# A change to a kernel

A Trainium2 kernel in raw Bass for eight cores. Each change is traced through the code before it is run; then its result is given, and at the end why.

## The inputs

From the reference program:

~~~python
kernel_name = 'mk_recurrent_d1_jaxref_2048_3717c6'
~~~

The reference program's inputs, by name, type and shape, before any split over the cores:

~~~text
L0_attn_x: float32 [4, 4096, 2048]
L0_attn_nu_log: float32 [256]
L0_attn_theta_log: float32 [256]
L0_attn_B_re: float32 [256, 2048]
L0_attn_B_im: float32 [256, 2048]
L0_attn_C_re: float32 [2048, 256]
L0_attn_C_im: float32 [2048, 256]
L0_attn_D: float32 [2048]
L0_ffn_w_router: float32 [2048]
L0_ffn_b_router: float32 []
L0_ffn_norm1_w: float32 [2048]
L0_ffn_wv: float32 [2048, 2048]
L0_ffn_bv: float32 [2048]
L0_ffn_wo: float32 [2048, 2048]
L0_ffn_norm2_w: float32 [2048]
L0_ffn_w_gate: float32 [2048, 5632]
L0_ffn_w_up: float32 [2048, 5632]
L0_ffn_w_down: float32 [5632, 2048]
~~~

## The kernel

This version passes the check below. Parts that the changes do not touch are left out, as marked.

~~~python
import numpy as np
import contextlib
import concourse.bass as bass
import concourse.mybir as mybir
from concourse.bass_utils import run_bass_kernel_spmd
F32 = mybir.dt.float32
BF16 = mybir.dt.bfloat16
U8 = mybir.dt.uint8
AL = mybir.AluOpType
AF = mybir.ActivationFunctionType
D = 2048
NK = 16
T = 2048
TS = 1024
NSUB = 2
FFC = 44
NG = 2
NR = 5
NWT = 32 + 2 * FFC + 3 * NK
L = 512
NCH = T // L
INV_D = float(np.float32(1.0 / D))
TWOPI = float(np.float32(2 * np.pi))
PI = float(np.pi)
C_NU, C_TH, C_MAG, C_COS, C_SIN = 0, 2, 4, 6, 8
C_S1, C_S2 = 10, 12
C_SW = 14
C_GR, C_GIM = 16, 18
C_BS = 20
C_T1, C_GAM = 24, 26
C_WR, C_WI = 28, 30
STARTS = [5, 8, 10, 12, 14, 16, 19, 21]
def stream_tile(w):
    if w < 64:
        return w % 32
    return 32 + (w - 64) % (NWT - 32)
def w_p3(s, e):
    return 32 * s + e
def w_p4(s, d):
    return 32 * s + NK + d
def w_p5(s, j):
    return 64 + (NWT - 32) * s + 2 * j
def w_p6(s, d):
    return 64 + (NWT - 32) * s + 2 * FFC + 3 * d
def unit_bank(u):
    return [0, 1, 2, 3, 6, 4, 5][u % 7] if u < 32 else (u - 32) % 6
def unit_ahead(u):
    return max(w for w in range(u) if unit_bank(w) == unit_bank(u))
DVE_CAST = [2, 5, 8, 11, 14]
NCA = NK - len(DVE_CAST)
def act_casts(k):
    return k + 1 - dve_casts(k)
def dve_casts(k):
    return len([t for t in DVE_CAST if t <= k])
def gu_pair(s, n):
    return n % 3 if s == 0 else (n + 2) % 4
def dn_bank(d):
    return 4 if d % 2 == 0 else 0
def xh_no(s, d):
    if s == 0:
        return d if d < 8 else None
    return None if 4 <= d < 10 else 8 + d if d < 4 else 2 + d
def hsq_no(s, d):
    return NK + NK * s + d
def st_tiles(e):
    return [] if e < 3 or e > 12 else [e - 3] if e < 7 else [2 * e - 10, 2 * e - 9]
NB_TILES = [0, 3, 3, 3, 4, 1, 2, 5, 3, 3, 5]
def nb_tiles(j):
    return range(sum(NB_TILES[:j]), sum(NB_TILES[:j + 1]))
R_START = 24
def u_units(c):
    return 2 * c
def build_nc():
    nc = bass.Bass("TRN2", target_bir_lowering=False)
    xT = nc.dram_tensor("xT", [D, T], F32, kind="ExternalInput")
    xNB = nc.dram_tensor("xNB", [D, T], F32, kind="ExternalInput")
    xTok = nc.dram_tensor("xTok", [TS, D], F32, kind="ExternalInput")
    xNBTok = nc.dram_tensor("xNBTok", [T, D], F32, kind="ExternalInput")
    wst = nc.dram_tensor("wst", [NWT, 128, 2048], F32, kind="ExternalInput")
    Bcat = nc.dram_tensor("Bcat", [128, NK * 512], F32, kind="ExternalInput")
    vparams = nc.dram_tensor("vparams", [128, 64], F32, kind="ExternalInput")
    router_w = nc.dram_tensor("router_w", [128, 16], F32, kind="ExternalInput")
    lru_in = nc.dram_tensor("lru_in", [128, 4], F32, kind="ExternalInput")
    brouter = nc.dram_tensor("brouter", [128, 1], F32, kind="ExternalInput")
    cmask = nc.dram_tensor("cmask", [128, 1], F32, kind="ExternalInput")
    out_d = nc.dram_tensor("out", [D, T], F32, kind="ExternalOutput")
    hsp = nc.dram_tensor("hspill", [D, T], F32)
    rowsp = nc.dram_tensor("rowspill", [3, TS], F32)
    nbrow = nc.dram_tensor("nbrow", [2 * NCH, L], F32)
    m_bc = nc.alloc_sbuf_tensor("m_bc", [128, T], F32)
    r_bc = nc.alloc_sbuf_tensor("r_bc", [128, T], F32)
    rr1_bc = nc.alloc_sbuf_tensor("rr1_bc", [128, T], F32)
    mask_bc = nc.alloc_sbuf_tensor("mask_bc", [128, T], U8)
    Hbf = nc.alloc_sbuf_tensor("Hbf", [128, 4 * T], BF16)
    vp = nc.alloc_sbuf_tensor("vp", [128, 64], F32)
    small = nc.alloc_sbuf_tensor("small", [128, 32], F32)
    ones_f = nc.alloc_sbuf_tensor("ones_f", [128, 128], F32)
    ones_bf = nc.alloc_sbuf_tensor("ones_bf", [128, 128], BF16)
    negones_bf = nc.alloc_sbuf_tensor("negones_bf", [128, 1], BF16)
    cmask_sb = nc.alloc_sbuf_tensor("cmask_sb", [128, 1], F32)
    br_sb = nc.alloc_sbuf_tensor("br_sb", [128, 1], F32)
    sw_sb = nc.alloc_sbuf_tensor("sw_sb", [128, 16], F32)
    tm = nc.alloc_sbuf_tensor("tm", [128, 80], F32)
    sw_t = nc.alloc_sbuf_tensor("sw_t", [128, 16], F32)
    arena = nc.alloc_sbuf_tensor("arena", [128, 164 * 256], F32)
    arena_bf = arena.ap().bitcast(BF16)
    def arF(off_kb, cols):
        return arena[:, off_kb * 256:off_kb * 256 + cols]
    def arB(off_kb, cols):
        return arena_bf[:, off_kb * 512:off_kb * 512 + cols]
    ps = [nc.alloc_psum_tensor("ps%d" % i, [128, 512], F32) for i in range(8)]
    x0 = [arF(4 * k, TS) for k in range(NK)]
    v_pl = [Hbf[:, e * TS:(e + 1) * TS] if e < 8 else arB(2 * e, TS) for e in range(NK)]
    h2_pl = [arB(32 + 2 * k, TS) for k in range(NK)]
    h1_pl = [arB(64 + 2 * k, TS) for k in range(NK)]
    ff_pl = [arB(2 * j if j < 16 else 96 + 2 * (j - 16) if j < 28 else 64 + 2 * (j - 28), TS)
             for j in range(FFC)]
    xl = [arF(o, TS) for o in (96, 100, 0, 4, 8, 12)]
    hr0 = [arF(104, TS), arF(108, TS)]
    accS = arF(104, TS)
    rowQ = arF(112, TS)
    xh = [arF(120 + 4 * i, TS) for i in range(4)]
    hsq = [arB(136, TS), arB(138, TS)]
    gx = [arF(136, 512), arF(138, 512)]
    t5 = [arF(140, 512), arF(142, 512)]
    ring = [arB(144 + 4 * i, 2048) for i in range(NR)]
    w1n = arB(109, 2 * NK)
    cpair, negc = tm[:, 16:18], tm[:, 0:NK]
    rms2 = [rr1_bc[:, s * TS:(s + 1) * TS] for s in range(NSUB)]
    hr1 = rr1_bc[:, 0:TS]
    tab = arF(112, 4 * L)
    Rre = [tab[:, 2 * g * L:(2 * g + 1) * L] for g in range(NG)]
    Rim = [tab[:, (2 * g + 1) * L:(2 * g + 2) * L] for g in range(NG)]
    tA, tB = arF(136, 256), arF(137, 256)
    bcat = arB(64, NK * 512)
    up_all = arF(80, 4 * L)
    upl = [up_all[:, i * L:(i + 1) * L] for i in range(4)]
    cpl = [arF(88 + 2 * i, L) for i in range(4)]
    pT = [rr1_bc[:, 0:L], rr1_bc[:, L:2 * L]]
    xc = [arB(120, NK * L), arB(96, NK * L)]
    nbt = [arF(24, 1024), arF(28, 1024)]
    nbst = arF(22, 12 * 32)
    nbtm = [tm[:, 8 * c:8 * c + 8] for c in range(NCH)]
    st1, mv1 = arF(104, 12 * NK), arF(108, 16)
    nbm, nbr = arF(136, L), arF(138, L)
    xc_buf = [0, 1, 0, 1, 0, 0, 0, 0]
    xc_use = [1, 1, 2, 2, 3, 4, 5, 6]
    es = contextlib.ExitStack()
    def sem(name):
        return es.enter_context(nc.semaphore(name))
    vp_in = sem("vp_in")
    small_in = sem("small_in")
    x0_in = [sem("x0_in%d" % i) for i in range(NK)]
    xl_in = [sem("xl_in%d" % i) for i in range(6)]
    rt_in = [sem("rt_in0"), sem("rt_in1")]
    xh_in = [sem("xh_in%d" % i) for i in range(4)]
    hr_in = [sem("hr_in0"), sem("hr_in1"), sem("hr_in2")]
    x6_in = [sem("x6_in0"), sem("x6_in1")]
    h6_in = [sem("h6_in0"), sem("h6_in1")]
# ... lines 160 to 189 left out
    rt_acc = sem("rt_acc")
    r_mm = sem("r_mm")
    mask_rdy = sem("mask_rdy")
    xl_sub = sem("xl_sub")
    h1_rdy = sem("h1_rdy")
    h1_dve = sem("h1_dve")
    p_mm = sem("p_mm")
    p_ev = sem("p_ev")
    v_rdy = sem("v_rdy")
    hsq_rdy = sem("hsq_rdy")
    hsq_mm = sem("hsq_mm")
    rms_dve = sem("rms_dve")
    rms_rdy = sem("rms_rdy")
    h2_tt = sem("h2_tt")
    h2_rdy = sem("h2_rdy")
    bs_mm = sem("bs_mm")
    bs_ev = sem("bs_ev")
    nbt_in = [sem("nbt_in0"), sem("nbt_in1")]
    nb_acc = sem("nb_acc")
    nrow_out = sem("nrow_out")
    nb_in = sem("nb_in")
    nb_free = sem("nb_free")
    u_mm = sem("u_mm")
    u_ev = sem("u_ev")
    nb_var = sem("nb_var")
    nb_root = sem("nb_root")
    h_made = sem("h_made")
    g_mm = sem("g_mm")
    up_mm = sem("up_mm")
    silu_rdy = sem("silu_rdy")
    ff_rdy = sem("ff_rdy")
    dn_mm = sem("dn_mm")
    ps_free = sem("ps_free")
    sel_rdy = sem("sel_rdy")
    g_rdy = sem("g_rdy")
    ep_done = sem("ep_done")
    def smc(c, w=1):
        return small[:, c:c + w]
    def o_tile(s, d):
        if xh_no(s, d) is None:
            return x0[d] if s == 0 else xl[(2 * NK + d - 4) % 6]
        return xh[xh_no(s, d) % 4]
    def spill_sem(s, d):
        if xh_no(s, d) is None:
            return (spilled_x0, 128) if s == 0 else (spilled_xl[d - 4], 16)
        return spilled[xh_no(s, d) % 4], 16 * (xh_no(s, d) // 4 + 1)
    def tensor(E):
        def weights(w):
            E.wait_ge(w_in[w % NR], 16 * (w // NR + 1))
            return ring[w % NR]
        def square_sum(n, bank, first, last):
            E.wait_ge(hsq_rdy, n + 1)
            for q in range(2):
                mm = E.matmul(ps[bank + q][:, :], ones_bf[:, :], hsq[n % 2][:, q * 512:(q + 1) * 512],
                              start=first, stop=last)
            mm.then_inc(hsq_mm, 1)
        def x_sum():
            E.wait_ge(acc_rdy, 1)
            for q in range(2):
                E.matmul(ps[6 + q][:, :], ones_f[:, :], accS[:, q * 512:(q + 1) * 512],
                         start=True, stop=True).then_inc(sm_mm, 1)
        def u_pair(c, pr):
            buf = xc[xc_buf[c]]
            E.wait_ge(u_ev, u_units(c) + pr)
            for i in range(2):
                for k in range(NK):
                    if i == 0 and k % 4 == 0:
                        E.wait_ge(xc_in[xc_buf[c]][k // 4], 16 * xc_use[c])
                    p = k * 512 + (pr + 2 * i) * 128
                    mm = E.matmul(ps[6 + i][:, :], bcat[:, p:p + 128], buf[:, k * L:(k + 1) * L],
                                  start=k == 0, stop=k == NK - 1)
            mm.then_inc(u_mm, 1)
        def b_sums():
            E.wait_ge(b_in, 16)
            for pl in range(4):
                for k in range(NK):
                    p = k * 512 + pl * 128
                    mm = E.matmul(ps[6][:, pl:pl + 1], bcat[:, p:p + 128], negones_bf[:, :],
                                  start=k == 0, stop=k == NK - 1)
            mm.then_inc(bs_mm, 1)
        def c_sum(e, wt):
            for k in range(NK):
                mm = E.matmul(ps[7][:, 2 * e:2 * e + 2], wt[:, k * 128:(k + 1) * 128], w1n[:, 2 * k:2 * k + 2],
                              start=k == 0, stop=k == NK - 1)
            mm.then_inc(c_mm, 1)
# ... lines 275 to 279 left out
        for k in range(NK):
# ... lines 281 to 284 left out
            for u in range(4):
                mm = E.matmul(ps[unit_bank(u)][:, :], first[u // 2][:, k * 128:(k + 1) * 128],
                              h1_pl[k][:, u % 2 * 512:(u % 2 + 1) * 512], start=k == 0, stop=k == NK - 1)
                if k == NK - 1:
                    mm.then_inc(p_mm, 1)
            square_sum(k, 4, k == 0, k == NK - 1)
        E.wait_ge(c_rd, 2)
        x_sum()
        for s in range(NSUB):
            for e in range(2 if s == 0 else 0, NK):
# ... lines 295 to 297 left out
                for q in range(2):
# ... lines 299 to 303 left out
                    for k in range(NK):
                        if s == 1 and e == 0 and q == 0:
                            E.wait_ge(h1_rdy, NCA + k + 1)
                        mm = E.matmul(ps[unit_bank(u)][:, :], wt[:, k * 128:(k + 1) * 128],
                                      h1_pl[k][:, q * 512:(q + 1) * 512], start=k == 0, stop=k == NK - 1)
                    mm.then_inc(p_mm, 1)
                    if s == 0 and q == 0:
                        if e >= 4:
# ... lines 312 to 315 left out
            for d in range(NK):
                wt = weights(w_p4(s, d))
                for q in range(2):
                    u = 64 * s + 32 + 2 * d + q
                    E.wait_ge(p_ev, unit_ahead(u) + 1)
                    for e in range(NK):
                        if d == 0:
                            E.wait_ge(v_rdy, 32 * s + 2 * e + q + 1)
                        mm = E.matmul(ps[unit_bank(u)][:, :], wt[:, e * 128:(e + 1) * 128],
                                      v_pl[e][:, q * 512:(q + 1) * 512], start=e == 0, stop=e == NK - 1)
                    mm.then_inc(p_mm, 1)
                if d >= 2:
                    if d == 2 and s == 0:
# ... lines 329 to 332 left out
        for s in range(NSUB):
            for j in range(FFC):
                wg = weights(w_p5(s, j))
                if j == 0:
                    E.wait_ge(h2_rdy, NK * (s + 1))
# ... lines 338 to 357 left out
                if s == 0 and j == 2:
                    E.wait_ge(rms_dve, 2)
                    b_sums()
                if s == 0 and j == STARTS[0]:
                    E.wait_ge(bs_ev, 1)
                if s == 0 and j - 1 in STARTS:
                    u_pair(STARTS.index(j - 1), 1)
                if s == 0 and j == R_START:
                    E.wait_ge(u_ev, u_units(2 * NCH))
                    E.wait_ge(w_sum, 1)
                    E.matmul(ps[6][:, 0:1], ones_f[:, :], sw_t[:, 0:1], start=True, stop=True).then_inc(s2_mm, 1)
                if s == 0 and j - R_START - NK in (0, 1):
# ... lines 370 to 375 left out
                    mm.then_inc(r_mm, 1)
                wu = weights(w_p5(s, j) + 1)
                for q in range(2):
                    bank = 2 * gu_pair(s, 2 * j + q) + 1
# ... lines 380 to 382 left out
                    mm.then_inc(up_mm, 1)
                if s == 0 and j in STARTS:
                    u_pair(STARTS.index(j), 0)
            for d in range(NK):
                b0 = dn_bank(d)
                for q in range(2):
# ... lines 389 to 394 left out
                    if s == 0 and d == 0:
                        E.wait_ge(u_ev, u_units(2 * NCH))
                    for t in range(3):
                        wd = weights(w_p6(s, d) + t)
# ... lines 399 to 413 left out
    def vector(E):
# ... lines 415 to 438 left out
        def mean_of_first():
            for q in range(2):
                cc = q * 512
                E.wait_ge(sm_mm, q + 1)
                mm = E.tensor_single_scalar(m_bc[:, cc:cc + 512], ps[6 + q][:, :], INV_D, AL.mult)
            mm.then_inc(m_rdy, 1)
            E.drain()
# ... lines 446 to 458 left out
        def scale_of_first():
            for q in range(2):
                cs = slice(q * 512, (q + 1) * 512)
                E.tensor_single_scalar(r_bc[:, cs], r_bc[:, cs], 1e-5, AL.add)
            E.drain()
            for q in range(2):
                cs = slice(q * 512, (q + 1) * 512)
                E.reciprocal(r_bc[:, cs], r_bc[:, cs]).then_inc(r_dve, 1)
        def c_read(e):
            E.wait_ge(c_mm, 2 if e < 2 else max(e + 1, 4))
            E.tensor_copy(cpair, ps[7][:, 2 * e:2 * e + 2]).then_inc(c_rd, 1)
            E.drain()
            E.tensor_tensor(negc[:, e:e + 1], cpair[:, 0:1], cpair[:, 1:2], AL.add)
            E.drain()
        var, t0, rv = tm[:, 24:32], tm[:, 32:40], tm[:, 48:56]
        rc, rc2 = tm[:, 56:64], tm[:, 64:72]
        def token_var():
            for i in range(8):
                E.bn_aggr(mv1[:, 2 * i:2 * i + 2], st1[:, 24 * i:24 * i + 24])
            E.drain()
            E.tensor_copy(tm[:, 72:80], mv1[:, 0:16:2])
            E.tensor_copy(var, mv1[:, 1:16:2])
            E.drain()
# ... lines 482 to 492 left out
        def router_acc(t):
            k, acc = t % NK, xh[2 + t // NK]
            E.wait_ge(rt_in[t % 2], 16 * (t // 2 + 1))
            if k == 0:
                E.tensor_single_scalar(acc, xh[t % 2], sw_sb[:, 0:1], AL.mult).then_inc(rt_acc, 1)
            else:
                E.scalar_tensor_tensor(acc, xh[t % 2], sw_sb[:, k:k + 1], acc, AL.mult, AL.add).then_inc(rt_acc, 1)
            E.drain()
        def router_mask(s):
            E.wait_ge(r_mm, s + 1)
            for q in range(2):
                cs = slice(s * TS + q * 512, s * TS + (q + 1) * 512)
                E.scalar_tensor_tensor(pT[q], m_bc[:, cs], smc(C_SW), ps[6 + q][:, :], AL.mult, AL.subtract)
            E.drain()
            for q in range(2):
                cs = slice(s * TS + q * 512, s * TS + (q + 1) * 512)
                E.tensor_tensor(pT[q], pT[q], r_bc[:, cs], AL.mult)
            E.drain()
            for q in range(2):
                cs = slice(s * TS + q * 512, s * TS + (q + 1) * 512)
                mm = E.tensor_single_scalar(mask_bc[:, cs], pT[q], br_sb[:, 0:1], AL.is_lt)
            mm.then_inc(mask_rdy, 1)
        def h1_sub(k):
            n = NK + k
            E.wait_ge(xl_in[n % 6], 16 * (n // 6 + 1))
            E.tensor_tensor(xl[n % 6], xl[n % 6], m_bc[:, TS:2 * TS], AL.subtract).then_inc(xl_sub, 1)
        def rms_of(s):
            E.wait_ge(hsq_mm, hsq_no(s, NK))
            for q in range(2):
                E.tensor_scalar(rms2[s][:, q * 512:(q + 1) * 512], ps[6 + q][:, :], INV_D, 1e-6, AL.mult, AL.add)
            E.drain()
            E.reciprocal(rms2[s][:, 0:512], rms2[s][:, 0:512])
            E.reciprocal(rms2[s][:, 512:1024], rms2[s][:, 512:1024])
            E.drain().then_inc(rms_dve, 1)
        def h2_scale(s, i):
            if s == 1:
                E.wait_ge(hr_in[2], 16 * (i + 1))
                E.tensor_tensor(hr1, hr1, rms2[1], AL.mult).then_inc(h2_tt, 1)
                return
            buf = hr0[i % 2]
            src = x0[NK - 1 - i] if i < 8 else buf
            if i >= 8:
                E.wait_ge(hr_in[i % 2], 16 * ((i - 8) // 2 + 1))
            elif i >= 2:
                E.wait_ge(h2_rdy, i - 1)
            E.tensor_tensor(buf, src, rms2[0], AL.mult).then_inc(h2_tt, 1)
        def table_level(t):
            g, n = t % 2, 2 << (t // 2)
# ... lines 541 to 571 left out
        re_one, im_one = slice(1, 4 * L, 2 * L), slice(L + 1, 4 * L, 2 * L)
        def chunk_turn():
            a, b, c, d = tab[:, re_end], tab[:, im_end], tab[:, re_one], tab[:, im_one]
            E.tensor_tensor(smc(C_WR, 2), a, c, AL.mult)
            E.tensor_tensor(smc(C_S1, 2), b, d, AL.mult)
            E.tensor_tensor(smc(C_WI, 2), a, d, AL.mult)
            E.tensor_tensor(smc(C_S2, 2), b, c, AL.mult)
            E.drain()
            E.tensor_tensor(smc(C_WR, 2), smc(C_WR, 2), smc(C_S1, 2), AL.subtract)
            E.tensor_tensor(smc(C_WI, 2), smc(C_WI, 2), smc(C_S2, 2), AL.add)
            E.drain()
            E.tensor_single_scalar(smc(C_WI, 2), smc(C_WI, 2), -1.0, AL.mult)
            E.drain()
        def token_sums(out, tile):
            E.bn_stats(out[:, 0:6], tile[:, 0:512])
            return E.bn_stats(out[:, 6:12], tile[:, 512:1024])
        def nb_var_of(c):
            E.drain()
            for i in range(4):
                E.bn_aggr(tm[:, 32 + 2 * i:34 + 2 * i], nbst[:, 96 * c + 24 * i:96 * c + 24 * i + 24])
            E.drain()
            E.tensor_copy(nbtm[c][:, 0:4], tm[:, 32:40:2])
            E.tensor_single_scalar(nbtm[c][:, 4:8], tm[:, 33:40:2], 1e-5, AL.add)
            E.drain()
            E.reciprocal(nbtm[c][:, 4:8], nbtm[c][:, 4:8])
            E.drain().then_inc(nb_var, 1)
        def u_out(c, g):
            E.wait_ge(u_mm, u_units(c) + g + 1)
            if c < NCH and g == 0:
                E.wait_ge(nb_in, 32 * (c + 1))
            cc = (c % NCH) * L
            mb, rb = (nbm, nbr) if c < NCH else (m_bc[:, cc:cc + L], r_bc[:, cc:cc + L])
            E.scalar_tensor_tensor(upl[2 * g], mb, smc(C_BS + 2 * g), ps[6][:, :], AL.mult, AL.add)
            E.scalar_tensor_tensor(upl[2 * g + 1], mb, smc(C_BS + 2 * g + 1), ps[7][:, :],
                                   AL.mult, AL.add).then_inc(u_ev, 1)
            E.drain()
            E.tensor_tensor(upl[2 * g], upl[2 * g], rb, AL.mult)
            mm = E.tensor_tensor(upl[2 * g + 1], upl[2 * g + 1], rb, AL.mult)
            if c < NCH and g == 1:
                mm.then_inc(nb_free, 1)
            E.drain()
        def turn(g):
            ur, ui, cr, ci = upl[2 * g], upl[2 * g + 1], cpl[2 * g], cpl[2 * g + 1]
            E.tensor_tensor(pT[0], ur, Rre[g], AL.mult)
            E.tensor_tensor(cr, ui, Rim[g], AL.mult)
            E.tensor_tensor(pT[1], ur, Rim[g], AL.mult)
            E.tensor_tensor(ci, ui, Rre[g], AL.mult)
            E.drain()
            E.tensor_tensor(cr, pT[0], cr, AL.subtract)
            E.tensor_tensor(ci, pT[1], ci, AL.add)
            E.drain()
        def scan(c):
# ... lines 624 to 626 left out
            E.drain()
            if c == 2 * NCH - 1:
                return
            gr, gi = up_all[:, re_end], up_all[:, im_end]
# ... lines 631 to 637 left out
            E.drain()
            if c == NCH - 1:
                E.tensor_single_scalar(smc(C_GR, 2), smc(C_GR, 2), cmask_sb[:, 0:1], AL.mult)
                E.tensor_single_scalar(smc(C_GIM, 2), smc(C_GIM, 2), cmask_sb[:, 0:1], AL.mult)
                E.drain()
        def turn_back(c, g):
            gr, gi = upl[2 * g], upl[2 * g + 1]
            cc = (c % NCH) * L
            hr = Hbf[:, 2 * g * T + cc:2 * g * T + cc + L]
            hi = Hbf[:, (2 * g + 1) * T + cc:(2 * g + 1) * T + cc + L]
# ... lines 648 to 676 left out
        for s in range(NSUB):
            c0 = s * TS
            for e in range(NK):
# ... lines 680 to 683 left out
                for q in range(2):
                    n = 32 * s + 2 * e + q
                    u = 64 * s + 2 * e + q
                    cc = c0 + q * 512
                    E.wait_ge(p_mm, u + 1)
                    if n >= 2:
                        E.wait_ge(v_rdy, n - 1)
# ... lines 691 to 700 left out
                if s == 0:
                    for t in st_tiles(e):
                        E.wait_ge(xl_in[t % 6], 16 * (t // 6 + 1))
                        token_sums(st1[:, 12 * t:12 * t + 12], xl[t % 6]).then_inc(st_acc, 1)
                    if e in (4, 6, 8, 10):
                        decay_part(e // 2 - 2)
# ... lines 707 to 719 left out
            for d in range(NK):
# ... lines 721 to 731 left out
                    E.wait_ge(xl_in[m % 6], 16 * (m // 6 + 1))
                E.tensor_tensor(xt, xt, m_bc[:, c0:c0 + TS], AL.subtract)
                E.drain()
                E.tensor_tensor(xt, xt, r_bc[:, c0:c0 + TS], AL.mult)
                E.drain()
                for q in range(2):
                    E.wait_ge(p_mm, u + q + 1)
                    E.tensor_tensor(xt[:, q * 512:(q + 1) * 512], xt[:, q * 512:(q + 1) * 512],
                                    ps[unit_bank(u + q)][:, :], AL.add).then_inc(p_ev, 1)
                if s == 0 and d >= 1:
                    h1_sub(d - 1)
                    if d == NK - 1:
                        h1_sub(d)
                if s == 1 and d < 4:
                    h2_scale(0, 12 + d)
                if s == 1 and d == 4:
                    chunk_turn()
        for s in range(NSUB):
            c0 = s * TS
            for j in range(FFC):
                if s == 0 and j == 0:
                    for d in range(4, 10):
                        E.wait_ge(*spill_sem(1, d))
                for q in range(2):
                    n = 2 * FFC * s + 2 * j + q
                    E.wait_ge(silu_rdy, n + 1)
                    E.wait_ge(up_mm, n + 1)
                    E.tensor_tensor(ff_pl[j][:, q * 512:(q + 1) * 512], t5[q],
                                    ps[2 * gu_pair(s, 2 * j + q) + 1][:, :], AL.mult).then_inc(ff_rdy, 1)
                    if s == 0 and q == 0 and j - 1 in STARTS:
                        turn(1)
                    if s == 0 and q == 0 and j - 2 in STARTS[NCH:]:
                        turn_back(STARTS.index(j - 2), 0)
                if s == 0 and j == 0:
                    rms_of(1)
                if s == 0 and j == 2:
# ... lines 768 to 770 left out
                    E.drain().then_inc(bs_ev, 1)
                if s == 0 and j - 1 in STARTS:
                    scan(STARTS.index(j - 1))
                if s == 0 and j - 2 in STARTS[NCH:]:
                    turn_back(STARTS.index(j - 2), 1)
                    if j - 2 == STARTS[-1]:
                        E.sem_inc(h_made, 1)
                if s == 0 and j == R_START - 1:
                    E.tensor_tensor(sw_t[:, 0:8], sw_sb[:, 0:8], sw_sb[:, 8:16], AL.add)
                    E.drain()
                    E.tensor_tensor(sw_t[:, 8:12], sw_t[:, 0:4], sw_t[:, 4:8], AL.add)
                    E.drain()
                    E.tensor_tensor(sw_t[:, 12:14], sw_t[:, 8:10], sw_t[:, 10:12], AL.add)
                    E.drain()
                    E.tensor_tensor(sw_t[:, 0:1], sw_t[:, 12:13], sw_t[:, 13:14], AL.add).then_inc(w_sum, 1)
                if s == 0 and j == R_START:
                    E.wait_ge(s2_mm, 1)
                    E.tensor_copy(smc(C_SW), ps[6][:, 0:1]).then_inc(mask_rdy, 1)
                if s == 0 and R_START <= j < R_START + NK:
                    router_acc(2 * (j - R_START))
                    router_acc(2 * (j - R_START) + 1)
                if s == 0 and j - R_START - NK in (0, 1):
                    router_mask(j - R_START - NK)
                for n in nb_tiles(j) if s == 0 else []:
                    E.wait_ge(nbt_in[n % 2], 16 * (n // 2 + 1))
                    token_sums(nbst[:, 12 * n:12 * n + 12], nbt[n % 2]).then_inc(nb_acc, 1)
                    if n % 8 == 7:
                        nb_var_of(n // 8)
                if s == 0 and j in STARTS:
                    u_out(STARTS.index(j), 0)
                    turn(0)
                    u_out(STARTS.index(j), 1)
            for d in range(NK):
                b0 = dn_bank(d)
                n = NK * s + d
                x6, h6 = xh[d % 2], xh[2 + d % 2]
                if s == 0 and d >= 1 and d <= 8:
                    if d == 1:
                        E.wait_ge(rms_rdy, 2)
                    h2_scale(1, 2 * (d - 1))
                E.wait_ge(x6_in[d % 2], 16 * (n // 2 + 1))
                E.wait_ge(h6_in[d % 2], 16 * (n // 2 + 1))
                for q in range(2):
                    cs = slice(q * 512, (q + 1) * 512)
                    cc = c0 + q * 512
# ... lines 816 to 836 left out
    def scalar(E):
        def decay_part(step):
            if step == 0:
                E.activation(smc(C_S1, 2), smc(C_NU, 2), AF.Abs)
                E.drain()
                E.activation(smc(C_S1, 2), smc(C_S1, 2), AF.Exp, bias=0.0, scale=-1.0)
                E.drain()
                E.activation(smc(C_S1, 2), smc(C_S1, 2), AF.Ln, bias=1.0, scale=1.0)
                E.copy(smc(C_S2, 2), smc(C_NU, 2))
                E.drain().then_inc(act_set, 1)
            elif step == 1:
                E.wait_ge(dve_set, 1)
                E.activation(smc(C_MAG, 2), smc(C_MAG, 2), AF.Exp, bias=0.0, scale=1.0)
                E.drain()
                E.activation(smc(C_MAG, 2), smc(C_MAG, 2), AF.Exp, bias=0.0, scale=-1.0).then_inc(act_set, 1)
                E.activation(smc(C_TH, 2), smc(C_TH, 2), AF.Exp, bias=0.0, scale=1.0)
                E.drain()
            elif step == 2:
                E.wait_ge(dve_set, 2)
                E.activation(smc(C_GAM, 2), smc(C_GAM, 2), AF.Sqrt, bias=0.0, scale=1.0).then_inc(act_set, 1)
                E.copy(smc(C_S1, 2), smc(C_TH, 2)).then_inc(act_set, 1)
            else:
                E.wait_ge(dve_set, 3)
                E.activation(smc(C_SIN, 2), smc(C_S1, 2), AF.Sin, bias=0.0, scale=1.0)
                E.activation(smc(C_S2, 2), smc(C_S1, 2), AF.Sin, bias=0.0, scale=0.5)
                E.drain().then_inc(act_set, 1)
        def square(n, src):
            if n >= 2:
                E.wait_ge(hsq_mm, n - 1)
            E.activation(hsq[n % 2], src, AF.Square, bias=0.0, scale=1.0).then_inc(hsq_rdy, 1)
        def rows_out(row, bank):
            E.copy(row[0:1, 0:512], ps[bank][0:1, :])
            E.copy(row[0:1, 512:1024], ps[bank + 1][0:1, :]).then_inc(row_cp, 1)
        def token_root():
            E.wait_ge(tm_var, 1)
            E.activation(tm[:, 56:72], tm[:, 56:72], AF.Sqrt, bias=0.0, scale=1.0).then_inc(tm_root, 1)
        def h1_scale(s, k):
            if s == 1:
                E.wait_ge(xl_sub, k + 1)
                E.wait_ge(p_mm, 32)
            E.activation(h1_pl[k], x0[k] if s == 0 else xl[(NK + k) % 6], AF.Identity, bias=0.0,
                         scale=vp[:, 16 + k:16 + k + 1]).then_inc(h1_rdy, 1)
        def nb_to_rows(c):
            E.wait_ge(nb_root, c + 1)
            for i in range(2):
                E.dma_start(out=nbrow[2 * c + i].rearrange("(p j) -> p j", j=4),
                            in_=nbtm[c][:, 4 * i:4 * i + 4]).then_inc(nrow_out, 16)
        def nb_to_all(c):
            E.wait_ge(nrow_out, 32 * (c + 1))
            if c == 0:
                E.wait_ge(hsq_mm, hsq_no(1, NK))
            else:
                E.wait_ge(nb_free, c)
            for i, to in enumerate((nbm, nbr)):
                E.dma_start(out=to, in_=nbrow[2 * c + i:2 * c + i + 1, :].broadcast_to([128, L])).then_inc(nb_in, 16)
        def hr_load(s, i):
            if s == 0:
                k = NK - 1 - i
                E.wait_ge(*spill_sem(0, k))
                E.wait_ge(h2_rdy, i - 1)
                E.dma_start(out=hr0[i % 2], in_=hsp[k * 128:(k + 1) * 128, 0:TS]).then_inc(hr_in[i % 2], 16)
            else:
                E.wait_ge(*spill_sem(1, i))
                E.wait_ge(h2_rdy, NK + i)
                E.dma_start(out=hr1, in_=hsp[i * 128:(i + 1) * 128, TS:2 * TS]).then_inc(hr_in[2], 16)
        def h2_cast(s, i):
            n = NK * s + i
            k = NK - 1 - i if s == 0 else i
            if s == 0 and i == 0:
                E.wait_ge(spilled_x0, 128)
            E.wait_ge(h2_tt, n + 1)
            E.activation(h2_pl[k], hr0[i % 2] if s == 0 else hr1, AF.Identity, bias=0.0,
                         scale=vp[:, 32 + k:32 + k + 1]).then_inc(h2_rdy, 1)
        E.wait_ge(vp_in, 16)
        for k in range(NK):
# ... lines 912 to 915 left out
        for q in range(2):
            cs = slice(q * 512, (q + 1) * 512)
            E.wait_ge(rr_dve, q + 1)
            E.activation(rr1_bc[:, cs], rr1_bc[:, cs], AF.Sqrt, bias=0.0, scale=1.0).then_inc(rr_rdy, 1)
        for s in range(NSUB):
            for e in range(NK):
                for q in range(2):
                    u = 64 * s + 2 * e + q
                    E.wait_ge(p_ev, u + 1)
                    E.activation(v_pl[e][:, q * 512:(q + 1) * 512], t5[q], AF.Identity,
                                 bias=vp[:, 48 + e:48 + e + 1], scale=1.0).then_inc(v_rdy, 1)
                if s == 0:
                    if e == 4:
# ... lines 929 to 933 left out
                    if e == 14:
                        for q in range(2):
                            cs = slice(q * 512, (q + 1) * 512)
                            E.wait_ge(r_dve, q + 1)
                            E.activation(r_bc[:, cs], r_bc[:, cs], AF.Sqrt, bias=0.0, scale=1.0).then_inc(r_rdy, 1)
                if s == 1 and e == 2:
                    E.wait_ge(rms_dve, 1)
                    E.activation(rms2[0], rms2[0], AF.Sqrt, bias=0.0, scale=1.0).then_inc(rms_rdy, 1)
                if s == 1 and e >= 4:
                    h2_cast(0, e - 4)
                    if e >= 10:
                        hr_load(0, e - 2)
            for d in range(NK):
                E.wait_ge(p_ev, 64 * s + 32 + 2 * d + 2)
                square(hsq_no(s, d), o_tile(s, d))
                if s == 0 and d >= 1:
                    h1_scale(1, d - 1)
                    if d == NK - 1:
                        h1_scale(1, d)
                if s == 1 and d < 4:
                    h2_cast(0, 12 + d)
                    if d < 2:
                        hr_load(0, 14 + d)
        for s in range(NSUB):
            for j in range(FFC):
                for q in range(2):
                    n = 2 * FFC * s + 2 * j + q
                    E.wait_ge(g_mm, n + 1)
                    if j >= 1:
                        E.wait_ge(ff_rdy, n - 1)
                    elif s == 1:
                        E.wait_ge(ep_done, 31 + q)
                    E.activation(t5[q], ps[2 * gu_pair(s, 2 * j + q)][:, :], AF.Silu, bias=0.0,
                                 scale=1.0).then_inc(silu_rdy, 1)
                if s == 0 and j == 0:
                    E.wait_ge(rms_dve, 2)
                    E.activation(rms2[1], rms2[1], AF.Sqrt, bias=0.0, scale=1.0).then_inc(rms_rdy, 1)
                if s == 0 and j in STARTS[:NCH]:
                    nb_to_all(STARTS.index(j))
                for n in nb_tiles(j) if s == 0 else []:
                    if n % 8 == 7:
                        rt = nbtm[n // 8][:, 4:8]
                        E.wait_ge(nb_var, n // 8 + 1)
                        E.activation(rt, rt, AF.Sqrt, bias=0.0, scale=1.0).then_inc(nb_root, 1)
                        nb_to_rows(n // 8)
            if s == 0:
                hr_load(1, 0)
            for d in range(NK):
                if s == 0 and d >= 1 and d <= 8:
                    h2_cast(1, 2 * (d - 1))
                    hr_load(1, 2 * (d - 1) + 1)
                for q in range(2):
                    E.wait_ge(sel_rdy, 32 * s + 2 * d + q + 1)
                    E.activation(gx[q], gx[q], AF.Silu, bias=0.0, scale=1.0).then_inc(g_rdy, 1)
                if s == 0 and d >= 1 and d <= 8:
                    h2_cast(1, 2 * (d - 1) + 1)
                    if d < 8:
                        hr_load(1, 2 * d)
    def sync(E):
        def rows_of(t, k, s):
            return t[k * 128:(k + 1) * 128, s * TS:(s + 1) * TS]
# ... lines 995 to 999 left out
            elif n >= 2:
                E.wait_ge(h1_rdy, act_casts(NK - 1))
                E.wait_ge(h1_dve, dve_casts(NK - 1))
                E.wait_ge(hsq_rdy, NK)
                E.wait_ge(acc_rdy, 1)
            if n < NK:
                src = xTok.ap().rearrange("(p j) d -> p j d", j=8)[:, n // 2, n % 2 * 1024:(n % 2 + 1) * 1024]
            else:
                src = rows_of(xT, n % NK if n < 2 * NK else n - 2 * NK + 4, 1)
            E.dma_start(out=xl[n % 6], in_=src).then_inc(xl_in[n % 6], 16)
        def xh_load(s, d):
            n = xh_no(s, d)
            if n >= 4:
                prev = [(t, k) for t in range(2) for k in range(NK) if xh_no(t, k) == n - 4][0]
                E.wait_ge(spilled[n % 4], 16 * (n // 4))
                E.wait_ge(hsq_rdy, hsq_no(*prev) + 1)
            E.dma_start(out=xh[n % 4], in_=rows_of(xT, d, s)).then_inc(xh_in[n % 4], 16)
        def to_rows():
            E.wait_ge(tm_root, 1)
            for i in range(3):
                E.dma_start(out=rowsp[i].rearrange("(p j) -> p j", j=8),
                            in_=tm[:, 56 + 8 * i:64 + 8 * i]).then_inc(row_out, 16)
            E.wait_ge(row_out, 48)
            E.dma_start(out=m_bc[:, TS:2 * TS], in_=rowsp[2:3, :].broadcast_to([128, TS])).then_inc(bc_in, 16)
            E.wait_ge(bc_in, 16)
            E.dma_start(out=rr1_bc[:, TS:2 * TS], in_=rowsp[1:2, :].broadcast_to([128, TS])).then_inc(bc_in, 16)
            E.dma_start(out=r_bc[:, TS:2 * TS], in_=rowsp[0:1, :].broadcast_to([128, TS])).then_inc(bc_in, 16)
        E.dma_start(out=vp[:, :], in_=vparams.ap()).then_inc(vp_in, 16)
        for k in range(NK):
            E.dma_start(out=x0[k], in_=rows_of(xT, k, 0)).then_inc(x0_in[k], 16)
        E.wait_ge(w_in[3], 16)
        for n in range(2):
            xl_load(n)
        E.dma_start(out=small[:, 0:4], in_=lru_in.ap()).then_inc(small_in, 16)
        E.dma_start(out=sw_sb[:, :], in_=router_w.ap()).then_inc(small_in, 16)
        E.dma_start(out=br_sb[:, :], in_=brouter.ap()).then_inc(small_in, 16)
        E.dma_start(out=cmask_sb[:, :], in_=cmask.ap()).then_inc(small_in, 16)
        E.wait_ge(w_in[4], 16)
        for n in range(2, NK + 6):
            xl_load(n)
            if 12 <= n < 15:
                xh_load(0, n - 12)
        to_rows()
        for s in range(NSUB):
            for d in range(NK):
                if s == 0 and d < 5:
                    xh_load(0, d + 3)
                elif s == 0 and d < 8:
                    xh_load(1, d - 5)
                elif s == 1 and d == 0:
                    xh_load(1, 3)
                elif s == 1 and (2 <= d < 6 or 11 <= d < 13):
                    xh_load(1, d + 8 if d < 6 else d + 3)
                if s == 1 or d < 8:
                    E.wait_ge(p_ev, 64 * s + 32 + 2 * d + 2)
                    E.dma_start(out=rows_of(hsp, d, s), in_=o_tile(s, d)).then_inc(spill_sem(s, d)[0], 16)
                if s == 0 and 1 <= d < NK - 5:
                    xl_load(NK + d + 5)
            if s == 0:
                E.wait_ge(p_ev, 64)
                for d in range(NK - 1, 7, -1):
                    E.dma_start(out=rows_of(hsp, d, s), in_=x0[d]).then_inc(spilled_x0, 16)
                for n in range(2 * NK, 2 * NK + 6):
                    xl_load(n)
        def x6_load(s, d):
            if NK * s + d >= 2:
                E.wait_ge(ep_done, 2 * (NK * s + d - 2) + 2)
            E.dma_start(out=xh[d % 2], in_=rows_of(xT, d, s)).then_inc(x6_in[d % 2], 16)
        def h6_load(s, d):
            n = NK * s + d
            if n >= 2:
                E.wait_ge(stored[d % 2], 16 * (n // 2))
            E.dma_start(out=xh[2 + d % 2], in_=rows_of(hsp, d, s)).then_inc(h6_in[d % 2], 16)
        E.wait_ge(p_mm, 128)
        for n in range(8 * NCH):
            if n >= 2:
                E.wait_ge(nb_acc, n - 1)
            E.dma_start(out=nbt[n % 2], in_=xNBTok[n // 8 * L:(n // 8 + 1) * L, :].rearrange(
                "(p j) d -> p j d", j=4)[:, n % 8 // 2, n % 2 * 1024:(n % 2 + 1) * 1024]).then_inc(nbt_in[n % 2], 16)
        E.wait_ge(u_mm, u_units(2 * NCH))
        for d in range(NK):
            E.wait_ge(*spill_sem(0, d))
            E.wait_ge(*spill_sem(1, d))
        for t in range(2 * NK):
            if t >= 2:
                E.wait_ge(rt_acc, t - 1)
            E.dma_start(out=xh[t % 2], in_=rows_of(xT, t % NK, t // NK)).then_inc(rt_in[t % 2], 16)
        E.wait_ge(rt_acc, 2 * NK)
        E.wait_ge(r_mm, 2)
        for n in range(2):
            x6_load(0, n)
            h6_load(0, n)
        for n in range(2 * NK):
            s, d = n // NK, n % NK
            E.wait_ge(ep_done, 2 * n + 2)
            E.dma_start(out=rows_of(out_d, d, s), in_=xh[2 + d % 2]).then_inc(stored[d % 2], 16)
# ... lines 1096 to 1100 left out
    def gpsimd(E):
        def b_load():
            E.wait_ge(p_mm, 96)
            E.dma_start(out=bcat, in_=Bcat.ap()).then_inc(b_in, 16)
        def chunk_load(c):
            buf = xc[xc_buf[c]].rearrange("p (k t) -> p k t", k=NK)
            src = (xNB if c < NCH else xT).ap().rearrange("(k p) t -> p k t", p=128)
            if c == 0:
                for d in range(12, 16):
                    E.wait_ge(*spill_sem(1, d))
                E.wait_ge(hsq_rdy, hsq_no(1, NK))
            elif c == 1:
                E.wait_ge(h2_rdy, NK)
                E.wait_ge(hsq_rdy, hsq_no(1, NK))
                for d in range(4, 10):
                    E.wait_ge(*spill_sem(1, d))
            elif c < 5:
                E.wait_ge(u_mm, u_units(c - 1))
            else:
                E.wait_ge(u_mm, u_units(c))
            cc = (c % NCH) * L
            for i in range(4):
                E.dma_start(out=buf[:, 4 * i:4 * i + 4, :],
                            in_=src[:, 4 * i:4 * i + 4, cc:cc + L]).then_inc(xc_in[xc_buf[c]][i], 16)
        for w in range(64 + 2 * (NWT - 32)):
            if 2 <= w < NR:
                E.wait_ge(x0_in[[7, 11, 14][w - 2]], 16)
            if w >= NR:
                used = w - NR
                i = (used - 64) % (NWT - 32)
                s = (used - 64) // (NWT - 32)
                if used < 64:
                    E.wait_ge(p_mm, 2 * used + 2)
                elif i < 2 * FFC:
                    E.wait_ge(up_mm if i % 2 else g_mm, 2 * (FFC * s + i // 2) + 2)
                else:
                    d, t = (i - 2 * FFC) // 3, (i - 2 * FFC) % 3
                    E.wait_ge(dn_mm, 6 * (NK * s + d) + 3 + t + 1)
                if used == w_p4(1, 14):
                    b_load()
                if used == w_p5(0, 1):
                    chunk_load(0)
                if used == w_p5(0, 4):
                    chunk_load(1)
                for c in range(2, 2 * NCH):
                    if used == w_p5(0, STARTS[c - 2 if c < 5 else c - 1] + 1) + 1:
                        chunk_load(c)
            E.dma_start(out=ring[w % NR], in_=wst[stream_tile(w)]).then_inc(w_in[w % NR], 16)
    with nc.Block() as block:
        block.tensor(tensor)
        block.vector(vector)
        block.scalar(scalar)
        block.sync(sync)
        block.gpsimd(gpsimd)
    es.close()
    return nc
_CACHE = {}
def _pack_inputs(inputs):
    f32 = np.float32
    x = np.asarray(inputs["L0_attn_x"], f32)
# ... lines 1161 to 1181 left out
    def col16(v):
        return np.ascontiguousarray(np.asarray(v, f32).reshape(NK, 128).T)
# ... lines 1184 to 1196 left out
    for c in range(8):
# ... lines 1198 to 1202 left out
        m.update(xT=xs, xNB=xnb, cmask=cm,
                 xTok=np.ascontiguousarray(x[b, half * T + TS:(half + 1) * T, :]),
                 xNBTok=np.ascontiguousarray(x[b, 0:T, :]))
        in_maps.append(m)
    return in_maps
def kernel(**inputs):
    in_maps = _pack_inputs(inputs)
    if "nc" not in _CACHE:
        _CACHE["nc"] = build_nc()
    nc = _CACHE["nc"]
    res = run_bass_kernel_spmd(nc, in_maps, core_ids=list(range(8)))
    out = np.empty((4, 4096, D), np.float32)
    for c in range(8):
        b, half = c // 2, c % 2
        out[b, half * T:(half + 1) * T, :] = res.results[c]["out"].T
    return out
~~~

## The check

Each version is built for the chip and then run in the instruction-level simulator with its race detector on. The run must end, and the outputs must be finite and agree with the reference within bounds. A version can fail by a data race, a semaphore race, a deadlock, NaN or inf, wrong values, a read of memory that it has not written, or a refusal by the build. The simulator fills memory that was never written with NaN and refuses most reads of bytes that still belong to an earlier tile.

## Change 1, to the kernel above

~~~diff
--- before.py
+++ after.py
@@ -29,7 +29,7 @@
 C_BS = 20
 C_T1, C_GAM = 24, 26
 C_WR, C_WI = 28, 30
-STARTS = [5, 8, 10, 12, 14, 16, 19, 21]
+STARTS = [4, 7, 10, 12, 14, 16, 19, 21]
 def stream_tile(w):
     if w < 64:
         return w % 32
@@ -64,9 +64,11 @@
     return NK + NK * s + d
 def st_tiles(e):
     return [] if e < 3 or e > 12 else [e - 3] if e < 7 else [2 * e - 10, 2 * e - 9]
-NB_TILES = [0, 3, 3, 3, 4, 1, 2, 5, 3, 3, 5]
+NBO = 10
+def nbo_tiles(d):
+    return [d - 2] if 2 <= d < 2 + NBO else []
 def nb_tiles(j):
-    return range(sum(NB_TILES[:j]), sum(NB_TILES[:j + 1]))
+    return [NBO + 2 * j, NBO + 2 * j + 1] if j <= 10 else []
 R_START = 24
 def u_units(c):
     return 2 * c
@@ -102,6 +104,7 @@
     sw_sb = nc.alloc_sbuf_tensor("sw_sb", [128, 16], F32)
     tm = nc.alloc_sbuf_tensor("tm", [128, 80], F32)
     sw_t = nc.alloc_sbuf_tensor("sw_t", [128, 16], F32)
+    nbst = nc.alloc_sbuf_tensor("nbst", [128, 96], F32)
     arena = nc.alloc_sbuf_tensor("arena", [128, 164 * 256], F32)
     arena_bf = arena.ap().bitcast(BF16)
     def arF(off_kb, cols):
@@ -138,8 +141,7 @@
     cpl = [arF(88 + 2 * i, L) for i in range(4)]
     pT = [rr1_bc[:, 0:L], rr1_bc[:, L:2 * L]]
     xc = [arB(120, NK * L), arB(96, NK * L)]
-    nbt = [arF(24, 1024), arF(28, 1024)]
-    nbst = arF(22, 12 * 32)
+    nbt = [arF(80 + 4 * i, 1024) for i in range(4)] + [arF(24, 1024), arF(28, 1024)]
     nbtm = [tm[:, 8 * c:8 * c + 8] for c in range(NCH)]
     st1, mv1 = arF(104, 12 * NK), arF(108, 16)
     nbm, nbr = arF(136, L), arF(138, L)
@@ -204,7 +206,7 @@
     h2_rdy = sem("h2_rdy")
     bs_mm = sem("bs_mm")
     bs_ev = sem("bs_ev")
-    nbt_in = [sem("nbt_in0"), sem("nbt_in1")]
+    nbt_in = [sem("nbt_in%d" % i) for i in range(6)]
     nb_acc = sem("nb_acc")
     nrow_out = sem("nrow_out")
     nb_in = sem("nb_in")
@@ -223,6 +225,8 @@
     sel_rdy = sem("sel_rdy")
     g_rdy = sem("g_rdy")
     ep_done = sem("ep_done")
+    def nbt_no(n):
+        return (n % 4, n // 4 + 1) if n < NBO else (4 + n % 2, (n - NBO) // 2 + 1)
     def smc(c, w=1):
         return small[:, c:c + w]
     def o_tile(s, d):
@@ -588,13 +592,19 @@
         def nb_var_of(c):
             E.drain()
             for i in range(4):
-                E.bn_aggr(tm[:, 32 + 2 * i:34 + 2 * i], nbst[:, 96 * c + 24 * i:96 * c + 24 * i + 24])
+                E.bn_aggr(tm[:, 32 + 2 * i:34 + 2 * i], nbst[:, 24 * i:24 * i + 24])
             E.drain()
             E.tensor_copy(nbtm[c][:, 0:4], tm[:, 32:40:2])
             E.tensor_single_scalar(nbtm[c][:, 4:8], tm[:, 33:40:2], 1e-5, AL.add)
             E.drain()
             E.reciprocal(nbtm[c][:, 4:8], nbtm[c][:, 4:8])
             E.drain().then_inc(nb_var, 1)
+        def nb_sums(n):
+            buf, use = nbt_no(n)
+            E.wait_ge(nbt_in[buf], 16 * use)
+            token_sums(nbst[:, 12 * (n % 8):12 * (n % 8) + 12], nbt[buf]).then_inc(nb_acc, 1)
+            if n % 8 == 7:
+                nb_var_of(n // 8)
         def u_out(c, g):
             E.wait_ge(u_mm, u_units(c) + g + 1)
             if c < NCH and g == 0:
@@ -746,6 +756,8 @@
                     h2_scale(0, 12 + d)
                 if s == 1 and d == 4:
                     chunk_turn()
+                for n in nbo_tiles(d) if s == 1 else []:
+                    nb_sums(n)
         for s in range(NSUB):
             c0 = s * TS
             for j in range(FFC):
@@ -792,10 +804,7 @@
                 if s == 0 and j - R_START - NK in (0, 1):
                     router_mask(j - R_START - NK)
                 for n in nb_tiles(j) if s == 0 else []:
-                    E.wait_ge(nbt_in[n % 2], 16 * (n // 2 + 1))
-                    token_sums(nbst[:, 12 * n:12 * n + 12], nbt[n % 2]).then_inc(nb_acc, 1)
-                    if n % 8 == 7:
-                        nb_var_of(n // 8)
+                    nb_sums(n)
                 if s == 0 and j in STARTS:
                     u_out(STARTS.index(j), 0)
                     turn(0)
@@ -877,6 +886,9 @@
             E.activation(h1_pl[k], x0[k] if s == 0 else xl[(NK + k) % 6], AF.Identity, bias=0.0,
                          scale=vp[:, 16 + k:16 + k + 1]).then_inc(h1_rdy, 1)
         def nb_to_rows(c):
+            rt = nbtm[c][:, 4:8]
+            E.wait_ge(nb_var, c + 1)
+            E.activation(rt, rt, AF.Sqrt, bias=0.0, scale=1.0).then_inc(nb_root, 1)
             E.wait_ge(nb_root, c + 1)
             for i in range(2):
                 E.dma_start(out=nbrow[2 * c + i].rearrange("(p j) -> p j", j=4),
@@ -954,6 +966,9 @@
                     h2_cast(0, 12 + d)
                     if d < 2:
                         hr_load(0, 14 + d)
+                for n in nbo_tiles(d) if s == 1 else []:
+                    if n % 8 == 7:
+                        nb_to_rows(n // 8)
         for s in range(NSUB):
             for j in range(FFC):
                 for q in range(2):
@@ -972,9 +987,6 @@
                     nb_to_all(STARTS.index(j))
                 for n in nb_tiles(j) if s == 0 else []:
                     if n % 8 == 7:
-                        rt = nbtm[n // 8][:, 4:8]
-                        E.wait_ge(nb_var, n // 8 + 1)
-                        E.activation(rt, rt, AF.Sqrt, bias=0.0, scale=1.0).then_inc(nb_root, 1)
                         nb_to_rows(n // 8)
             if s == 0:
                 hr_load(1, 0)
@@ -1014,6 +1026,12 @@
                 E.wait_ge(spilled[n % 4], 16 * (n // 4))
                 E.wait_ge(hsq_rdy, hsq_no(*prev) + 1)
             E.dma_start(out=xh[n % 4], in_=rows_of(xT, d, s)).then_inc(xh_in[n % 4], 16)
+        def nb_load(n):
+            buf, use = nbt_no(n)
+            if use > 1:
+                E.wait_ge(nb_acc, n - 3 if n < NBO else n - 1)
+            E.dma_start(out=nbt[buf], in_=xNBTok[n // 8 * L:(n // 8 + 1) * L, :].rearrange(
+                "(p j) d -> p j d", j=4)[:, n % 8 // 2, n % 2 * 1024:(n % 2 + 1) * 1024]).then_inc(nbt_in[buf], 16)
         def to_rows():
             E.wait_ge(tm_root, 1)
             for i in range(3):
@@ -1050,6 +1068,10 @@
                     xh_load(1, 3)
                 elif s == 1 and (2 <= d < 6 or 11 <= d < 13):
                     xh_load(1, d + 8 if d < 6 else d + 3)
+                if s == 1 and d == 0:
+                    E.wait_ge(p_mm, 96)
+                if s == 1 and d < NBO:
+                    nb_load(d)
                 if s == 1 or d < 8:
                     E.wait_ge(p_ev, 64 * s + 32 + 2 * d + 2)
                     E.dma_start(out=rows_of(hsp, d, s), in_=o_tile(s, d)).then_inc(spill_sem(s, d)[0], 16)
@@ -1071,11 +1093,8 @@
                 E.wait_ge(stored[d % 2], 16 * (n // 2))
             E.dma_start(out=xh[2 + d % 2], in_=rows_of(hsp, d, s)).then_inc(h6_in[d % 2], 16)
         E.wait_ge(p_mm, 128)
-        for n in range(8 * NCH):
-            if n >= 2:
-                E.wait_ge(nb_acc, n - 1)
-            E.dma_start(out=nbt[n % 2], in_=xNBTok[n // 8 * L:(n // 8 + 1) * L, :].rearrange(
-                "(p j) d -> p j d", j=4)[:, n % 8 // 2, n % 2 * 1024:(n % 2 + 1) * 1024]).then_inc(nbt_in[n % 2], 16)
+        for n in range(NBO, 8 * NCH):
+            nb_load(n)
         E.wait_ge(u_mm, u_units(2 * NCH))
         for d in range(NK):
             E.wait_ge(*spill_sem(0, d))
@@ -1138,9 +1157,9 @@
                     E.wait_ge(dn_mm, 6 * (NK * s + d) + 3 + t + 1)
                 if used == w_p4(1, 14):
                     b_load()
-                if used == w_p5(0, 1):
+                if used == w_p5(0, 0):
                     chunk_load(0)
-                if used == w_p5(0, 4):
+                if used == w_p5(0, 3):
                     chunk_load(1)
                 for c in range(2, 2 * NCH):
                     if used == w_p5(0, STARTS[c - 2 if c < 5 else c - 1] + 1) + 1:
~~~

### Trace

1. The hunks, in order.
 - `STARTS` begins 4, 7 instead of 5, 8.
 - `NB_TILES` gives way to `NBO = 10`, `nbo_tiles`, and a two-per-j `nb_tiles`.
 - `nbst` becomes its own [128, 96] tensor, reused by every chunk.
 - `nbt` becomes six buffers: four at 80..96 KB, two at 24..32 KB. `nbt_in` grows to six semaphores, indexed by `nbt_no`.
 - `nb_var_of` reads `nbst` without the chunk offset; `nb_sums` holds the old wait, sums and variance.
 - Vector runs ten tiles in the output-projection loop at s=1, the rest in the FF loop.
 - Scalar: the square root moves into `nb_to_rows`, also called from the projection loop.
 - Sync: `nb_load` runs in the spill loop, with a `p_mm` 96 wait at d=0; the rest follow `p_mm` 128.
 - GpSimd: `chunk_load(0)` and `chunk_load(1)` move one j earlier.

2. Tile schedule. `nbo_tiles(d)` gives tile d-2 for d=2..11, hence tiles 0..9. `nb_tiles(j)` gives 10,11 at j=0, 14,15 at j=2, 22,23 at j=6 and 30,31 at j=10. All 32 appear once, in order. Variances of chunks 0, 1, 2, 3 therefore come at d=9, j=2, j=6, j=10.

3. Buffers at 80..96 KB. The former users are `h1_pl[8..15]` (64+2k KB). PE reads them up to the end of the s=1 input projection, units 64..95. Sync's `E.wait_ge(p_mm, 96)` before `nb_load(0)` covers all of them, and PE's own waits had covered the writers. Next users are `upl` (80..88) and `cpl` (88..96), first written by Vector at j=4. Vector itself summed tile 9 at d=11, with many drains between, and no load goes into those four buffers after tile 9. `bcat` is 64..80 and does not touch them. Closed.

4. Buffers at 24..32 KB. `v_pl[12..15]` lie there, read until `p_mm` 128, which sync still awaits before tile 10. The next writer is `ff_pl[12]` at j=12; tile 31 is summed at j=10 on the same engine. Closed.

5. Load counts. n=4 waits `nb_acc >= 1`, so tile 0 is summed before buffer 0 is refilled; n=9 waits 6, tile 5, the same buffer 1. n=10 and 11 are first uses. n=12 waits 11, so tile 10 is done; n=31 waits 30, so tile 29 is done. `nbt_in` targets: tile 8 is buffer 0, use 3, 48; tile 12 is buffer 4, use 2, 32. Each buffer has its own semaphore and one load in flight. Closed.

6. Can sync block? At d, `nb_load(d)` needs Vector's tile d-4, summed at d-2. The x tiles Vector needs by then were requested earlier: 0..3 by sync d=0, 4..9 by the `xl_load` run, 10..13 at d=2..5, 14 and 15 at d=11 and 12, while the tile 9 load at d=9 needs only Vector d=7. The `p_mm` 96 wait at d=0 needs only loads already issued. No cycle shows.

7. `nbst` reuse and `tm`. Tile 8 writes slot 0 after `nb_var_of(0)` has aggregated and drained, on one engine. `tm[:, 0:8]` overlaps `negc`, whose printed builder and presumable readers belong to the earlier projection; lines 691-700 are left out. The added tensor costs 384 bytes per partition while the old one was inside the arena. Growth is small. Scalar's root waits `nb_var >= c+1`, and the DMA waits `nb_root >= c+1`.

8. Chunk loads. `chunk_load(0)` keeps its spill and `hsq_rdy` 48 waits, and `chunk_load(1)` its `h2_rdy` 16 and spill waits. `chunk_load(2)` fires at `w_p5(0, 5) + 1`, after `up_mm` of j=5. `u_pair(0, 1)` is issued before that up matmul, so `u_mm >= 2` can be met. `chunk_load(3)` follows j=8 likewise. `bs_ev` is awaited by PE at j=4 and given by Vector at j=2. Closed.

9. The row bounce. `nb_to_rows(c)` issues two DMAs, each `.then_inc(nrow_out, 16)`; `nb_to_all(c)` does `E.wait_ge(nrow_out, 32 * (c + 1))`. Scalar order before: the old cumulative tile counts put tiles 7, 15, 23, 31 at j=3, 6, 8, 10, with `nb_to_all` at j=5, 8, 10, 12, and it precedes `nb_to_rows` inside one j. So rows(0), all(0), rows(1), all(1), rows(2), all(2), rows(3), all(3): one pair in flight at each wait.

10. Scalar order now: rows(0) at d=9, rows(1) at j=2, all(0) at j=4, rows(2) at j=6, all(1) at j=7, rows(3) at j=10 after all(2), all(3) at j=12. When all(0) waits for 32, up to 64 increments are outstanding: four DMAs on one semaphore. Does something hold rows(1) until rows(0) has landed? `nb_to_rows(1)` waits `nb_var >= 2` and `nb_root >= 2`, which come from Vector and Scalar compute. Vector's path to tile 15 depends on `nbt_in` and `silu_rdy`, never on `nrow_out`; `nb_in` is first awaited at j=4. So nothing orders them. The Trainium skill's DMA page says completion is not FIFO per issuing engine, and that two DMAs in flight on one semaphore let a wait pass before the earlier one has landed. Value 32 can thus be met by engine completions of chunk 1's rows mixed with chunk 0's.

11. The same at all(1): rows(2) at j=6 is issued before the wait for 64 at j=7, so rows(1) and rows(2) may mix. At all(2), rows(3) comes later on the same engine, so only three pairs have been issued when 96 is awaited and that wait is sound. all(3) awaits the full 128.

12. Consequence. The `nbrow` read of chunk 0 is no longer ordered with its write either, a DRAM race following from the same wait. `nb_in` stays sound, since all(c) waits `nb_free >= c`, given after Vector consumed the prior pair.

13. Weighing. Buffers, counts and progress close. The ambiguous `nrow_out` wait follows from issue order on one queue and so exists on every schedule; the unordered DRAM read is its effect. In practice rows(0) probably lands long before, so values would likely be right, but a detector that ignores timing should report the wait itself. The forecast is a semaphore race at `nb_to_all(0)`.

Verdict before the run: it fails with a semaphore race (chance of passing: 9 in 100).

### Result

The version was refused by the build.

~~~text
AssertionError: ran out of SBUF while allocating tensor arena (dt.float32[128, 41984]); need 167936B, have 167744B (base=61600, top=229344)
  line 1230, in kernel: _CACHE["nc"] = build_nc()
  line 108, in build_nc: arena = nc.alloc_sbuf_tensor("arena", [128, 164 * 256], F32)
~~~

## Trying a fix

The build stops at `arena`: it needs 167936 B per partition and 167744 B remain, so 192 B are missing. The added `nbst` of [128, 96] fp32 takes 96 * 4 = 384 B ahead of it; before the change `nbst` lay inside `arena`, and 192 B were spare. Step 7 counted the 384 B but set no total against them. Its old place at 22 KB is `v_pl[11]`, still live at s=1, so a repair must shrink the tensor. Two tiles form one `bn_aggr` group of 24 columns; aggregating per pair into `tm[:, 32:40]` needs only 96 B. The refusal also hides the fault of steps 9 to 11: two pairs of DMAs in flight on `nrow_out`. A wait for `32 * c` before each new pair orders them.

~~~diff
--- before.py
+++ after.py
@@ -105,5 +105,5 @@
     tm = nc.alloc_sbuf_tensor("tm", [128, 80], F32)
     sw_t = nc.alloc_sbuf_tensor("sw_t", [128, 16], F32)
-    nbst = nc.alloc_sbuf_tensor("nbst", [128, 96], F32)
+    nbst = nc.alloc_sbuf_tensor("nbst", [128, 24], F32)
     arena = nc.alloc_sbuf_tensor("arena", [128, 164 * 256], F32)
     arena_bf = arena.ap().bitcast(BF16)
@@ -591,8 +591,4 @@
             return E.bn_stats(out[:, 6:12], tile[:, 512:1024])
         def nb_var_of(c):
-            E.drain()
-            for i in range(4):
-                E.bn_aggr(tm[:, 32 + 2 * i:34 + 2 * i], nbst[:, 24 * i:24 * i + 24])
-            E.drain()
             E.tensor_copy(nbtm[c][:, 0:4], tm[:, 32:40:2])
             E.tensor_single_scalar(nbtm[c][:, 4:8], tm[:, 33:40:2], 1e-5, AL.add)
@@ -603,5 +599,10 @@
             buf, use = nbt_no(n)
             E.wait_ge(nbt_in[buf], 16 * use)
-            token_sums(nbst[:, 12 * (n % 8):12 * (n % 8) + 12], nbt[buf]).then_inc(nb_acc, 1)
+            token_sums(nbst[:, 12 * (n % 2):12 * (n % 2) + 12], nbt[buf]).then_inc(nb_acc, 1)
+            if n % 2 == 1:
+                i = n % 8 // 2
+                E.drain()
+                E.bn_aggr(tm[:, 32 + 2 * i:34 + 2 * i], nbst[:, 0:24])
+                E.drain()
             if n % 8 == 7:
                 nb_var_of(n // 8)
@@ -891,4 +892,5 @@
             E.activation(rt, rt, AF.Sqrt, bias=0.0, scale=1.0).then_inc(nb_root, 1)
             E.wait_ge(nb_root, c + 1)
+            E.wait_ge(nrow_out, 32 * c)
             for i in range(2):
                 E.dma_start(out=nbrow[2 * c + i].rearrange("(p j) -> p j", j=4),
~~~

`nbst` now costs 96 B where 192 B were spare, so `arena` fits with 96 B left. Drains on both sides of each `bn_aggr` separate it from the sums before and after. Each row pair is issued only once the earlier pairs have landed, which also orders the `nbrow` reads. The new risks are a left-out user of `tm[:, 32:40]` in the s=1 projection and a race in the early loads that the refusal hid. Neither shows in the printed lines, so a pass is likely. Chance of passing: 82 in 100.

The patched version passed the check.

The build accepts the patched version and the check passes; it was not run on a chip. It cures the shortage and keeps the change. "so a repair must shrink the tensor" is too strong: freeing the missing bytes in another allocation ahead of `arena` would do. The `nrow_out` wait was not tested alone. It gives up overlap between the row writes of successive chunks; one semaphore per chunk would mend the same wait.

## Why change 1 failed

The rule is from the message: every SBUF allocation ahead of `arena` lowers what is left for it, and `arena` is granted only if the whole of it fits. In the passing kernel `nbst` was a view of `arena` and cost nothing.

The shared `nrow_out` is a separate fault, which no run showed. Among DMAs on one semaphore, a count that a wait leaves out is safe only when it is ordered after the wait or after the increments that the wait counts. Before the change, `nb_to_all(c)` preceded `nb_to_rows(c + 1)` on Scalar.

On a chip. The build refuses this version, so no program exists and nothing reaches a chip.

The trace in hindsight. Step 7 went wrong: "The added tensor costs 384 bytes per partition while the old one was inside the arena. Growth is small." It saw that `nbst` left the arena, whose size did not shrink, and that a new allocation appeared, and assumed room without forming the total.

The printed shapes allow it. Before `arena` they come to 45002 bytes unpadded, the new `nbst` included. The SBUF page of the Trainium skill gives 224 KiB active less 16 KiB of descriptor scratch, 212992 bytes; less 167936 for `arena`, 45056 remain. That is 54 bytes of slack before any padding of `negones_bf`, `cmask_sb` and `br_sb`, which are 2, 4 and 4 bytes wide. The message's top, 229344, is 32 bytes under 224 KiB, and its base, 61600, is 45216 above zero once 16 KiB of scratch is taken off, so the builder likely charges more than the 45002. The build was plainly at risk.

Step 13 then ranked a runtime race first with no build check behind it. Steps 9 to 12 hold by the code, but their race could show only after a build. The patched version orders the row writes, so its pass does not test that race.

To carry over. When a change adds or widens an SBUF allocation, as when a view of a large arena becomes a tensor of its own, add up every allocation in bytes against the usable partition, allowing for padding of narrow tensors, however small the growth.
